# A change to a kernel

A Trainium2 kernel in Tile for eight cores. Each change is traced through the code before it is run; then its result is given, and at the end why.

## The inputs

From the reference program:

~~~python
kernel_name = 'mk_flamingo_gated_d1_seqx_r4_3b7e6b'
~~~

The reference program's inputs, by name, type and shape, before any split over the cores:

~~~text
x: bfloat16 [32, 112, 256]
ctx_1024: bfloat16 [32, 375, 256]
g_xattn: bfloat16 [1]
g_ffn: bfloat16 [1]
L0_xattn_Wq: bfloat16 [256, 256]
L0_xattn_bq: bfloat16 [256]
L0_xattn_Wk: bfloat16 [256, 256]
L0_xattn_bk: bfloat16 [256]
L0_xattn_Wv: bfloat16 [256, 256]
L0_xattn_bv: bfloat16 [256]
L0_xattn_Wo: bfloat16 [256, 256]
L0_xattn_bo: bfloat16 [256]
L0_ffn_w_router: bfloat16 [8, 256]
L0_ffn_w1: bfloat16 [8, 256, 352]
L0_ffn_w2: bfloat16 [8, 352, 256]
L0_ffn_w3: bfloat16 [8, 256, 352]
~~~

## The kernel

This version passes the check below.

~~~python
from concourse import bass, mybir
from concourse.kernels.custom_comms.operand import get_peer_info
from concourse.libnrt import PhysicalAddress, logical_to_physical_core_id
F32 = mybir.dt.float32
BF = mybir.dt.bfloat16
F16 = mybir.dt.float16
I32 = mybir.dt.int32
AF = mybir.ActivationFunctionType
OP = mybir.AluOpType
ET = mybir.EngineType
NB, T, D, KT, KP = 4, 112, 256, 3, 125
E, H = 8, 352
def input_shard_spec():
    c = ("core_a", "core_b", "hbm")
    return {"x": (c, None, None), "ctx_1024": (c, None, None)}
def kernel(tc, ins, outs):
    nc = tc.nc
    x, ctx, out = ins["x"], ins["ctx_1024"], outs[0]
    p = "L0_xattn_"
    with (
        tc.sbuf_pool(name="const", bufs=1) as cst,
        tc.sbuf_pool(name="big", bufs=1) as big,
        tc.sbuf_pool(name="work", bufs=2) as wk,
        tc.sbuf_pool(name="small", bufs=4) as sw,
        tc.psum_pool(name="psS", bufs=2) as psS,
        tc.psum_pool(name="psO", bufs=1) as psO,
        tc.psum_pool(name="psM", bufs=3) as psM,
        tc.manual_schedule(engines={ET.PE, ET.Activation, ET.DVE, ET.Pool, ET.SP}),
    ):
        x_sb = big.tile([T, NB, D], BF, name="x_sb")
        ctx_sb = [big.tile([KP, KT, D], BF, name=f"ctx_sb{b}") for b in range(NB)]
        W = {n: cst.tile([128, 2, D], BF, name=n) for n in ("Wk", "Wq", "Wv", "Wo")}
        rows = cst.tile([1, 3, D], BF, name="rows")
        grow = cst.tile([1, 2], BF, name="grow")
        wr_sb = cst.tile([E, D], BF, name="wr_sb")
        w1 = cst.tile([128, E * 2 * H + 32], BF, name="w1")
        w3 = cst.tile([128, E * 2 * H + 32], BF, name="w3")
        w2 = cst.tile([128, E, 3, D], BF, name="w2")
        def load_w(q, n):
            q.dma_start(out=W[n][:], in_=ins[p + n].rearrange("(k p) c -> p k c", p=128))
        def load_ctx(q, b):
            q.dma_start(out=ctx_sb[b][:], in_=ctx[b].rearrange("(p k) d -> p k d", k=KT))
        def load_row(q, dst, n):
            q.dma_start(out=dst, in_=ins[n].rearrange("(o c) -> o c", o=1))
        load_ctx(nc.sync, 0)
        nc.scalar.dma_start(out=x_sb[:, 0], in_=x[0])
        load_w(nc.sync, "Wk")
        load_row(nc.scalar, rows[:, 0], p + "bq")
        load_w(nc.scalar, "Wq")
        load_w(nc.sync, "Wv")
        nc.sync.dma_start(out=x_sb[:, 1:], in_=x[1:].rearrange("b t d -> t b d"))
        load_ctx(nc.sync, 1)
        load_row(nc.sync, grow[:, 0:1], "g_xattn")
        load_row(nc.sync, grow[:, 1:2], "g_ffn")
        load_row(nc.sync, rows[:, 1], p + "bv")
        load_row(nc.sync, rows[:, 2], p + "bo")
        load_w(nc.sync, "Wo")
        nc.sync.dma_start(out=wr_sb[:], in_=ins["L0_ffn_w_router"][:, :])
        load_ctx(nc.sync, 2)
        load_ctx(nc.sync, 3)
        for e0 in range(0, E, 2):
            es = slice(e0, e0 + 2)
            for w, n in ((w1, "L0_ffn_w1"), (w3, "L0_ffn_w3")):
                nc.sync.dma_start(out=w[:, e0 * 2 * H:(e0 + 2) * 2 * H].rearrange("p (e k h) -> p e k h", e=2, k=2),
                                  in_=ins[n][es].rearrange("e (k p) h -> p e k h", p=128))
            if e0 % 4 == 0:
                e4 = slice(e0, e0 + 4)
                for k in range(2):
                    nc.sync.dma_start(out=w2[:, e4, k], in_=ins["L0_ffn_w2"][e4, k * 128:(k + 1) * 128].rearrange("e p c -> p e c"))
                nc.sync.dma_start(out=w2[:96, e4, 2], in_=ins["L0_ffn_w2"][e4, 256:352].rearrange("e p c -> p e c"))
        idb = cst.tile([128, 128], BF, name="idb")
        nc.gpsimd.memset(idb[:], 0.0)
        nc.gpsimd.affine_select(out=idb[:], in_=idb[:], compare_op=OP.not_equal, fill=1.0, base=0,
                                pattern=[[-1, 128]], channel_multiplier=1)
        pi = cst.tile([128, 1], I32, name="pi")
        nc.gpsimd.iota(pi[:], pattern=[[0, 1]], base=0, channel_multiplier=1)
        onesb = cst.tile([1, 128], BF, name="onesb")
        nc.vector.memset(onesb[:], 1.0)
        onesh = cst.tile([1, T], F16, name="onesh")
        nc.vector.memset(onesh[:], 1.0)
        mhalf = cst.tile([T, NB], F32, name="mhalf")
        nc.vector.memset(mhalf[:], -0.5)
        zb = cst.tile([128, 128], BF, name="zb")
        nc.vector.memset(zb[:], 0.0)
        ebase = cst.tile([T, E], F32, name="ebase")
        nc.vector.memset(ebase[:], 2.718281828459045)
        warm = cst.tile([T, 2], F32, name="warm")
        nc.scalar.activation(warm[:], mhalf[:, :2], AF.Exp)
        ctxT = big.tile([128, 2, NB, KT, 128], BF, name="ctxT")
        nc.vector.memset(ctxT[:, :, :, :, KP:], 0.0)
        idh = cst.tile([128, 128], F16, name="idh")
        nc.vector.tensor_copy(idh[:], idb[:])
        nc.vector.tensor_scalar(pi[:], pi[:], 4, 3, OP.arith_shift_right, OP.bitwise_and)
        msk = cst.tile([128, 4], F32, name="msk")
        for v in range(4):
            nc.vector.tensor_scalar(msk[:, v:v + 1], pi[:], float(v), 0.25, OP.is_equal, OP.mult)
        mk4 = cst.tile([128, 4, T], F16, name="mk4")
        nc.vector.tensor_copy(mk4[:], msk[:].unsqueeze(2).broadcast_to([128, 4, T]))
        kT = big.tile([128, 2, NB, KT, 128], BF, name="kT")
        V = big.tile([128, NB, KT, 16, 17], BF, name="V")
        qm = big.tile([128, NB, 2, 4, T], F16, name="qm")
        P = [[big.tile([128, 16 * T + 16], BF, name=f"P{i}{k}") for k in range(KT)] for i in range(2)]
        xb = big.tile([T, NB, D], F32, name="xb")
        x1 = big.tile([T, NB, D], F32, name="x1")
        xfT = big.tile([128, 2, NB, T], F16, name="xfT")
        gate = big.tile([T, NB, E], F32, name="gate")
        wrT = cst.tile([128, 2, E], BF, name="wrT")
        mine = [big.tile([T, D], BF, name=f"mine{b}") for b in range(NB)]
        cols = cst.tile([128, 2], F32, name="cols")
        tg = cst.tile([128, 2], F32, name="tg")
        live = {}
        def ln_stats(src, tag):
            st = wk.tile([T, 6], F32, name="st" + tag)
            mv = wk.tile([T, 2], F32, name="mv" + tag)
            nc.vector.bn_stats(st[:], src)
            nc.vector.bn_aggr(mv[:], st[:])
            rs = wk.tile([T, 1], F32, name="rs" + tag)
            nc.gpsimd.tensor_scalar(rs[:], mv[:, 1:2], 1e-5, None, OP.add)
            nc.gpsimd.tensor_tensor(rs[:], rs[:], mhalf[:, :1], OP.pow)
            return mv, rs
        def ln_apply(eng, dst, src, mv, rs):
            eng.tensor_scalar(dst, src, mv[:, 0:1], rs[:, 0:1], OP.subtract, OP.mult)
        def q_ln(b):
            live["ln1", b] = ln_stats(x_sb[:, b], "a")
        def q_apply(b):
            mv, rs = live["ln1", b]
            xn = wk.tile([T, D], F16, name="xn")
            ln_apply(nc.vector, xn[:], x_sb[:, b], mv, rs)
            live["xn", b] = xn
        def q_tr(b):
            xp = psM.tile([128, 2, T], F16, name="m")
            for k in range(2):
                nc.tensor.transpose(xp[:, k], live["xn", b][:, k * 128:(k + 1) * 128], idh[:T, :T])
            xnT = wk.tile([128, 2, T], F16, name="xnT")
            nc.vector.tensor_copy(xnT[:], xp[:])
            live["xnT", b] = xnT
        def q_proj(b, gs, act=False):
            qp = psM.tile([128, 2, T], F32, name="m")
            q = wk.tile([128, 2, T], F16, name="q")
            for g in gs:
                for k in range(2):
                    nc.tensor.matmul(qp[:, g], lhsT=W["Wq"][:, k, g * 128:(g + 1) * 128], rhs=live["xnT", b][:, k],
                                     start=k == 0 and g == gs[0], stop=k == 1, skip_group_check=True)
            for g in gs:
                if act:
                    nc.scalar.activation(q[:, g], qp[:, g], AF.Identity, bias=cols[:, g:g + 1])
                else:
                    nc.vector.tensor_scalar(q[:, g], qp[:, g], cols[:, g:g + 1], None, OP.add)
            for g in gs:
                nc.vector.tensor_tensor(qm[:, b, g], q[:, g].unsqueeze(1).broadcast_to([128, 4, T]), mk4[:], OP.mult)
        def ctx_tr(b, k, act=False):
            cp = psM.tile([128, KT, 128], BF, name="m")
            for t in range(KT):
                nc.tensor.transpose(cp[:, t, :KP], ctx_sb[b][:, t, k * 128:(k + 1) * 128], idb[:KP, :KP])
            if act:
                nc.scalar.activation(ctxT[:, k, b, :, :KP], cp[:, :, :KP], AF.Copy)
            else:
                nc.vector.tensor_copy(ctxT[:, k, b, :, :KP], cp[:, :, :KP])
        def k_proj(b, g, act=False):
            kp = psM.tile([128, KT, 128], F32, name="m")
            for k in range(2):
                nc.tensor.matmul(kp[:], lhsT=W["Wk"][:, k, g * 128:(g + 1) * 128], rhs=ctxT[:, k, b], start=k == 0, stop=k == 1)
            if act:
                nc.scalar.activation(kT[:, g, b], kp[:], AF.Copy)
            else:
                nc.vector.tensor_copy(kT[:, g, b], kp[:])
        def v_proj(b, t):
            vp = psM.tile([128, 16, 16], F32, name="m")
            for k in range(2):
                nc.tensor.matmul(vp[:], lhsT=ctxT[:, k, b, t], rhs=W["Wv"][:, k], start=k == 0, stop=k == 1)
            nc.scalar.activation(V[:, b, t, :, :16], vp[:], AF.Copy)
        def scores(b, t, g):
            s = psS.tile([128, 2, 512], F32, name="s")
            for r in range(2):
                rr = slice(r * 64, r * 64 + 64)
                nc.tensor.matmul(s[:, r, :4 * T], lhsT=kT[rr, g, b, t], rhs=qm[rr, b, g], start=True, stop=True)
            nc.scalar.activation(
                P[b % 2][t][:, g * 8 * T:(g + 1) * 8 * T].rearrange("p (r c) -> p r c", r=2),
                s[:, :, :4 * T], AF.Exp)
        def av(b, t):
            if t == 0:
                live["o", b] = psO.tile([128, 16, 17], F32, name="o")
            o = live["o", b]
            for h in range(16):
                nc.tensor.matmul(o[:, h], lhsT=P[b % 2][t][:KP, h * T:h * T + 128], rhs=V[:KP, b, t, h],
                                 start=(t == 0 and h == 0), stop=t == KT - 1, skip_group_check=True)
            if t == KT - 1:
                rs = sw.tile([T, 16, 1], F32, name="rs")
                nc.vector.reciprocal(rs[:], o[:T, :, 16:17])
                on = wk.tile([T, 16, 16], F16, name="on")
                nc.vector.tensor_tensor(on[:], o[:T, :, :16], rs[:].broadcast_to([T, 16, 16]), OP.mult)
                live["on", b] = on
        def o_tr(b):
            onf = live["on", b][:].rearrange("p h d -> p (h d)")
            op = psM.tile([128, 2, T], F16, name="m")
            for k in range(2):
                nc.tensor.transpose(op[:, k], onf[:, k * 128:(k + 1) * 128], idh[:T, :T])
            oT = wk.tile([128, 2, T], F16, name="oT")
            nc.vector.tensor_copy(oT[:], op[:])
            live["oT", b] = oT
        def o_proj(b):
            oT = live["oT", b]
            ap = psM.tile([T, D], F32, name="m")
            for k in range(2):
                nc.tensor.matmul(ap[:], lhsT=oT[:, k], rhs=W["Wo"][:, k], start=k == 0, stop=k == 1)
            nc.vector.scalar_tensor_tensor(x1[:, b], ap[:], tg[:T, 0:1], xb[:, b], OP.mult, OP.add)
            mv, rs = ln_stats(x1[:, b], "b")
            xf = wk.tile([T, D], F16, name="xf")
            ln_apply(nc.gpsimd, xf[:], x1[:, b], mv, rs)
            live["xf", b] = xf
        def xf_tr(b):
            fp = psM.tile([128, 2, T], F16, name="m")
            for k in range(2):
                nc.tensor.transpose(fp[:, k], live["xf", b][:, k * 128:(k + 1) * 128], idh[:T, :T])
            nc.vector.tensor_copy(xfT[:, :, b], fp[:])
        def router(b):
            lp = psM.tile([T, E], F32, name="m")
            for k in range(2):
                nc.tensor.matmul(lp[:], lhsT=xfT[:, k, b], rhs=wrT[:, k], start=k == 0, stop=k == 1)
            l = sw.tile([T, E], F32, name="l")
            nc.vector.tensor_copy(l[:], lp[:])
            m8 = sw.tile([T, 8], F32, name="m8")
            nc.vector.max(m8[:], l[:])
            ex = sw.tile([T, E], F32, name="ex")
            nc.vector.tensor_scalar(ex[:], l[:], m8[:, 0:1], None, OP.subtract)
            nc.gpsimd.tensor_tensor(ex[:], ebase[:], ex[:], OP.pow)
            live["r", b] = l, m8, ex
        def gates(b):
            l, m8, ex = live["r", b]
            sm = sw.tile([T, 1], F32, name="sm")
            nc.vector.reduce_sum(sm[:], ex[:], axis=mybir.AxisListType.X)
            nc.vector.reciprocal(sm[:], sm[:])
            nc.vector.scalar_tensor_tensor(ex[:], l[:], m8[:, 1:2], ex[:], OP.is_ge, OP.mult)
            nc.vector.tensor_scalar(gate[:, b], ex[:], sm[:], tg[:T, 1:2], OP.mult, OP.mult)
        wp = psS.tile([128, 2, 512], F32, name="s")
        for i in range(24):
            nc.tensor.matmul(wp[:, 0, :128], lhsT=zb[:], rhs=zb[:], start=True, stop=True)
        q_ln(0)
        for i in range(2):
            for k in range(KT):
                nc.gpsimd.memset(P[i][k][:, 16 * T:], 0.0)
        nc.gpsimd.memset(V[:, :, :, :, 16:17], 1.0)
        nc.gpsimd.memset(w1[:, E * 2 * H:], 0.0)
        nc.gpsimd.memset(w3[:, E * 2 * H:], 0.0)
        ctx_tr(0, 0)
        ctx_tr(0, 1, act=True)
        q_apply(0)
        cp = psO.tile([128, 2], F32, name="o")
        for i in range(2):
            nc.tensor.matmul(cp[:, i:i + 1], lhsT=rows[:, 0, i * 128:(i + 1) * 128], rhs=onesb[:, :1],
                             start=i == 0, stop=True, skip_group_check=True)
        nc.vector.tensor_copy(cols[:], cp[:])
        q_tr(0)
        k_proj(0, 0, act=True)
        q_proj(0, (0,), act=True)
        k_proj(0, 1, act=True)
        q_proj(0, (1,), act=False)
        def once(i):
            if i == 4:
                gp = psM.tile([128, 2], F32, name="m")
                nc.tensor.matmul(gp[:], lhsT=onesb[:], rhs=grow[:], start=True, stop=True)
                nc.scalar.activation(tg[:], gp[:], AF.Tanh)
            elif i == 5:
                bvc = psM.tile([128, 2], F32, name="m")
                for k in range(2):
                    nc.tensor.matmul(bvc[:, k:k + 1], lhsT=rows[:, 1, k * 128:(k + 1) * 128], rhs=onesb[:, :1],
                                     start=k == 0, stop=True, skip_group_check=True)
                bvs = cst.tile([128, 2], BF, name="bvs")
                nc.vector.tensor_copy(bvs[:], bvc[:])
                live["bvs"] = bvs
            elif i == 6:
                bvs = live["bvs"]
                bp = psM.tile([1, D], F32, name="m")
                for k in range(2):
                    nc.tensor.matmul(bp[:], lhsT=bvs[:, k:k + 1], rhs=W["Wo"][:, k], start=k == 0, stop=k == 1)
                brow = cst.tile([1, D], F16, name="brow")
                nc.vector.tensor_tensor(brow[:], bp[:], rows[:, 2], OP.add)
                live["brow"] = brow
            elif i == 7:
                bb = psM.tile([T, D], F32, name="m")
                nc.tensor.matmul(bb[:], lhsT=onesh[:], rhs=live["brow"][:], start=True, stop=True)
                bbs = cst.tile([T, D], F32, name="bbs")
                nc.vector.tensor_scalar(bbs[:], bb[:], tg[:T, 0:1], None, OP.mult)
                live["bbs"] = bbs
            elif i == 8:
                wrp = psM.tile([128, 2, E], BF, name="m")
                for k in range(2):
                    nc.tensor.transpose(wrp[:, k], wr_sb[:, k * 128:(k + 1) * 128], idb[:E, :E])
                nc.vector.tensor_copy(wrT[:], wrp[:])
            if i in (8, 9, 14, 20):
                b = (8, 9, 14, 20).index(i)
                nc.gpsimd.tensor_tensor(xb[:, b], live["bbs"][:], x_sb[:, b], OP.add)
        for b in range(NB):
            for j in range(6):
                nxt = b + 1 < NB
                scores(b, j // 2, j % 2)
                if j < 3:
                    v_proj(b, j)
                if j in (1, 3, 5) and (b or j > 1):
                    av(*((b - 1, 2) if j == 1 else (b, j // 2 - 1)))
                if j == 0:
                    if nxt:
                        q_ln(b + 1)
                        ctx_tr(b + 1, 0)
                elif j == 1:
                    if nxt:
                        q_apply(b + 1)
                    if b > 1:
                        xf_tr(b - 2)
                elif j == 2:
                    if nxt:
                        ctx_tr(b + 1, 1)
                        q_tr(b + 1)
                    if b > 1:
                        router(b - 2)
                elif j == 3:
                    if b:
                        o_tr(b - 1)
                    if nxt:
                        q_proj(b + 1, (0, 1))
                elif j == 4:
                    if nxt:
                        k_proj(b + 1, 0)
                    if b:
                        o_proj(b - 1)
                else:
                    if nxt:
                        k_proj(b + 1, 1)
                    if b > 1:
                        gates(b - 2)
                once(6 * b + j)
        def up(ps, w, e, m, rhs, start):
            for k in range(2):
                c = (e * 2 + k) * H + m * 128
                nc.tensor.matmul(ps, lhsT=w[:, c:c + 128], rhs=rhs[:, k], start=start and k == 0, stop=k == 1, skip_group_check=True)
        def act_mul(s, j, n, tag):
            sl = sw.tile([128, j, n], BF, name="sl" + tag)
            hs = sw.tile([128, j, n], BF, name="hs" + tag)
            return sl, hs
        def pair(parts, bs):
            n = len(bs) * T
            rhs = xfT[:, :, bs[0]:bs[0] + len(bs)]
            s = psS.tile([128, 2, 512], F32, name="s")
            for i, (e, m) in enumerate(parts):
                up(s[:, i, :n], w1, e, m, rhs, True)
                up(s[:, i, n:2 * n], w3, e, m, rhs, False)
            sl, hs = act_mul(s, 2, n, "a")
            nc.scalar.activation(sl[:], s[:, :, :n], AF.Silu)
            nc.vector.tensor_tensor(hs[:], s[:, :, n:2 * n], sl[:], OP.mult)
            return hs
        def single(e, b):
            s = psS.tile([128, 2, 512], F32, name="s")
            for i, w in enumerate((w1, w3)):
                for m in range(3):
                    up(s[:, i, m * T:(m + 1) * T], w, e, m, xfT[:, :, b], m == 0)
            sl, hs = act_mul(s, 3, T, "b")
            nc.scalar.activation(sl[:].rearrange("p m t -> p (m t)"), s[:, 0, :3 * T], AF.Silu)
            nc.vector.tensor_tensor(hs[:].rearrange("p m t -> p (m t)"), s[:, 1, :3 * T], sl[:].rearrange("p m t -> p (m t)"), OP.mult)
            return hs
        def down(y, e, lhs, start):
            for m in range(3):
                mw = min(128, H - m * 128)
                nc.tensor.matmul(y, lhsT=lhs[m][:mw], rhs=w2[:mw, e, m], start=m == 0 and start, stop=m == 2, skip_group_check=True)
        def accumulate(y, e, b):
            dst = mine[b][:] if e == E - 1 else x1[:, b]
            nc.vector.scalar_tensor_tensor(dst, y, gate[:, b, e:e + 1], x1[:, b], OP.mult, OP.add)
        def project(e, bs, chunks):
            y = psM.tile([T, 2, D], F32, name="m")
            for i, b in enumerate(bs):
                down(y[:, i], e, [c[:, i * T:(i + 1) * T] for c in chunks], i == 0)
            for i, b in enumerate(bs):
                accumulate(y[:, i], e, b)
        def project1(e, b, hs):
            y = psM.tile([T, D], F32, name="m")
            down(y[:], e, [hs[:, m] for m in range(3)], True)
            accumulate(y[:], e, b)
        jobs = []
        for bs in ([0, 1], [2, 3]):
            for e in range(0, E if bs[0] == 0 else E - 2, 2):
                jobs += [([(e, 0), (e, 1)], bs), ([(e, 2), (e + 1, 2)], bs), ([(e + 1, 0), (e + 1, 1)], bs)]
        jobs += [(E - 2, 2), (E - 1, 2), (E - 2, 3), (E - 1, 3)]
        done = []
        def flush(i):
            if isinstance(jobs[i][0], int):
                project1(*jobs[i], done[i])
                return
            (e, m), _ = jobs[i][0]
            if m == 2:
                project(e, jobs[i][1], [done[i - 1][:, 0], done[i - 1][:, 1], done[i][:, 0]])
            elif e % 2:
                project(e, jobs[i][1], [done[i][:, 0], done[i][:, 1], done[i - 1][:, 1]])
        av(3, 2)
        tail = {1: [lambda: o_tr(3)], 2: [lambda: xf_tr(2)], 3: [lambda: o_proj(3)], 4: [lambda: router(2)],
                6: [lambda: gates(2)], 7: [lambda: xf_tr(3)], 8: [lambda: router(3)], 10: [lambda: gates(3)]}
        for i, (a, bs) in enumerate(jobs):
            done.append(single(a, bs) if isinstance(a, int) else pair(a, bs))
            for f in tail.get(i, ()):
                f()
            if i > 1:
                flush(i - 2)
        flush(len(jobs) - 2)
        flush(len(jobs) - 1)
        every = [big.tile([T, 8, D], BF, name=f"every{b}") for b in range(NB)]
        o = out.rearrange("(r b) t d -> b t r d", r=8)
        with tc.collective(replica_groups=[list(range(8))], shared_outs=[t[:] for t in every], sems=NB) as cc:
            for arm in tc.SwitchCoreId([ET.Pool, ET.SP]):
                rank = arm.logical % 8
                base = arm.logical - rank
                def address(r):
                    return PhysicalAddress.from_phys(logical_to_physical_core_id(base + r, arm.node_id_4), arm.pa.node_id)
                if rank:
                    peer = get_peer_info(arm.pa, address(0))
                    for b in range(NB):
                        cc.remote_dma(every[b][:, rank], mine[b][:], remote_sem=cc.sems[b], pid=peer.peer_pid,
                                      routing_id=peer.peer_routing_id, dma_engine_mask=peer.peer_dma_mask)
                else:
                    cc.wait_entry_barrier(synchronizes=[t[:] for t in every])
                    total = sum(bin(get_peer_info(address(r), arm.pa).peer_dma_mask).count("1") for r in range(1, 8))
                    for b in range(NB):
                        cc.wait_inc(cc.sems[b], total, acquire=[every[b][:]])
                        nc.sync.dma_start(out=o[b, :, 0], in_=mine[b][:])
                        nc.sync.dma_start(out=o[b, :, 1:], in_=every[b][:, 1:])
~~~

## The check

Each version is built for the chip and then run in the instruction-level simulator with its race detector on. The run must end, and the outputs must be finite and agree with the reference within bounds. A version can fail by a data race, a semaphore race, a deadlock, NaN or inf, wrong values, a read of memory that it has not written, or a refusal by the build. The simulator fills memory that was never written with NaN and refuses most reads of bytes that still belong to an earlier tile. Tile gives a tile its slot at its first write; tiles of one tag take their slots in the order in which the code first writes them, while other ready work may be reordered; a deadlock over slots is found when the kernel is built.

## Change 1, to the kernel above

~~~diff
--- before.py
+++ after.py
@@ -22,6 +22,7 @@
         tc.sbuf_pool(name="big", bufs=1) as big,
         tc.sbuf_pool(name="work", bufs=2) as wk,
         tc.sbuf_pool(name="small", bufs=4) as sw,
+        tc.sbuf_pool(name="fallback", bufs=2) as fb,
         tc.psum_pool(name="psS", bufs=2) as psS,
         tc.psum_pool(name="psO", bufs=1) as psO,
         tc.psum_pool(name="psM", bufs=3) as psM,
@@ -100,6 +101,10 @@
         V = big.tile([128, NB, KT, 16, 17], BF, name="V")
         qm = big.tile([128, NB, 2, 4, T], F16, name="qm")
         P = [[big.tile([128, 16 * T + 16], BF, name=f"P{i}{k}") for k in range(KT)] for i in range(2)]
+        ssum = big.tile([T, NB, 16], F32, name="ssum")
+        bad = [cst.tile([1, 1], I32, name=f"bad{i}") for i in range(2)]
+        onesc = cst.tile([T, 1], BF, name="onesc")
+        nc.gpsimd.memset(onesc[:], 1.0)
         xb = big.tile([T, NB, D], F32, name="xb")
         x1 = big.tile([T, NB, D], F32, name="x1")
         xfT = big.tile([128, 2, NB, T], F16, name="xfT")
@@ -186,7 +191,8 @@
                                  start=(t == 0 and h == 0), stop=t == KT - 1, skip_group_check=True)
             if t == KT - 1:
                 rs = sw.tile([T, 16, 1], F32, name="rs")
-                nc.vector.reciprocal(rs[:], o[:T, :, 16:17])
+                nc.vector.tensor_copy(ssum[:, b], o[:T, :, 16])
+                nc.vector.reciprocal(rs[:], ssum[:, b].unsqueeze(2))
                 on = wk.tile([T, 16, 16], F16, name="on")
                 nc.vector.tensor_tensor(on[:], o[:T, :, :16], rs[:].broadcast_to([T, 16, 16]), OP.mult)
                 live["on", b] = on
@@ -232,6 +238,62 @@
             nc.vector.reciprocal(sm[:], sm[:])
             nc.vector.scalar_tensor_tensor(ex[:], l[:], m8[:, 1:2], ex[:], OP.is_ge, OP.mult)
             nc.vector.tensor_scalar(gate[:, b], ex[:], sm[:], tg[:T, 1:2], OP.mult, OP.mult)
+        def check_sums(i):
+            ok = sw.tile([T, 2, 16], F32, name="ok")
+            okb = sw.tile([T, 2, 16], BF, name="okb")
+            sl = ssum[:, 2 * i:2 * i + 2]
+            nc.gpsimd.tensor_scalar(ok[:], sl, 1e-15, None, OP.is_ge)
+            live["ok", i] = okb
+            hi = sw.tile([T, 2, 16], F32, name="hi")
+            nc.gpsimd.tensor_scalar(hi[:], sl, 1e25, None, OP.is_le)
+            nc.gpsimd.tensor_tensor(okb[:], ok[:], hi[:], OP.mult)
+        def check_count(i):
+            cp = psM.tile([1, 32], F32, name="m")
+            nc.tensor.matmul(cp[:], lhsT=onesc[:], rhs=live["ok", i][:].rearrange("p b h -> p (b h)"), start=True, stop=True)
+            cnt = sw.tile([1, 1], F32, name="cnt")
+            nc.vector.reduce_sum(cnt[:], cp[:], axis=mybir.AxisListType.X)
+            nc.vector.tensor_scalar(bad[i][:], cnt[:], float(T * 32), None, OP.not_equal)
+        def exact(i):
+            nonlocal wk, sw
+            kept, wk, sw = (wk, sw), fb, fb
+            v_bad = nc.values_load(bad[i][:], engines=(ET.PE, ET.Activation, ET.DVE, ET.Pool, ET.SP), min_val=0, max_val=1)
+            with tc.If(v_bad != 0):
+                for b in (2 * i, 2 * i + 1):
+                    on = wk.tile([T, 16, 16], F16, name="on")
+                    live["on", b] = on
+                    for g in range(2):
+                        with tc.For_i(0, 4, 1) as v:
+                            qc = wk.tile([128, 1, T], F16, name="qc")
+                            nc.vector.tensor_copy(qc[:], qm[:, b, g, bass.ds(v, 1)])
+                            for r in range(2):
+                                rr = slice(64 * r, 64 * r + 64)
+                                h = g * 8 + r * 4 + v
+                                vh = wk.tile([KP, KT, 1, 17], BF, name="vh")
+                                nc.vector.tensor_copy(vh[:], V[:KP, b, :, bass.ds(h, 1)])
+                                sp = psM.tile([T, KT, KP], F32, name="m")
+                                nc.tensor.matmul(sp[:], lhsT=qc[rr, 0], rhs=kT[rr, g, b, :, :KP], start=True, stop=True)
+                                mx = sw.tile([T, 1], F32, name="mx")
+                                nc.vector.reduce_max(mx[:], sp[:].rearrange("p k c -> p (k c)"), axis=mybir.AxisListType.X)
+                                nc.vector.tensor_scalar(mx[:], mx[:], -1.0, None, OP.mult)
+                                pe = wk.tile([T, KT, KP], BF, name="pe")
+                                nc.scalar.activation(pe[:], sp[:], AF.Exp, bias=mx[:])
+                                tp = psM.tile([KP, KT, 128], BF, name="m")
+                                for t in range(KT):
+                                    nc.tensor.transpose(tp[:, t, :T], pe[:, t], idb[:T, :T])
+                                pT = wk.tile([KP, KT, T], BF, name="pT")
+                                nc.vector.tensor_copy(pT[:], tp[:, :, :T])
+                                op = psM.tile([T, 17], F32, name="m")
+                                for t in range(KT):
+                                    nc.tensor.matmul(op[:], lhsT=pT[:, t], rhs=vh[:, t, 0], start=t == 0, stop=t == KT - 1)
+                                rc = sw.tile([T, 1], F32, name="rc")
+                                nc.vector.reciprocal(rc[:], op[:, 16:17])
+                                nc.vector.tensor_scalar(on[:, bass.ds(h, 1)], op[:, :16].unsqueeze(1), rc[:], None, OP.mult)
+                    o_tr(b)
+                    o_proj(b)
+                    xf_tr(b)
+                    router(b)
+                    gates(b)
+            wk, sw = kept
         wp = psS.tile([128, 2, 512], F32, name="s")
         for i in range(24):
             nc.tensor.matmul(wp[:, 0, :128], lhsT=zb[:], rhs=zb[:], start=True, stop=True)
@@ -323,7 +385,11 @@
                         k_proj(b + 1, 0)
                     if b:
                         o_proj(b - 1)
+                    if b == 2:
+                        check_sums(0)
                 else:
+                    if b == 3:
+                        check_count(0)
                     if nxt:
                         k_proj(b + 1, 1)
                     if b > 1:
@@ -389,9 +455,11 @@
                 project(e, jobs[i][1], [done[i - 1][:, 0], done[i - 1][:, 1], done[i][:, 0]])
             elif e % 2:
                 project(e, jobs[i][1], [done[i][:, 0], done[i][:, 1], done[i - 1][:, 1]])
+        exact(0)
         av(3, 2)
-        tail = {1: [lambda: o_tr(3)], 2: [lambda: xf_tr(2)], 3: [lambda: o_proj(3)], 4: [lambda: router(2)],
-                6: [lambda: gates(2)], 7: [lambda: xf_tr(3)], 8: [lambda: router(3)], 10: [lambda: gates(3)]}
+        tail = {1: [lambda: o_tr(3)], 2: [lambda: xf_tr(2), lambda: check_sums(1)], 3: [lambda: o_proj(3)], 4: [lambda: router(2)],
+                6: [lambda: gates(2)], 7: [lambda: xf_tr(3)], 8: [lambda: router(3)], 9: [lambda: check_count(1)], 10: [lambda: gates(3)],
+                11: [lambda: exact(1)]}
         for i, (a, bs) in enumerate(jobs):
             done.append(single(a, bs) if isinstance(a, int) else pair(a, bs))
             for f in tail.get(i, ()):
~~~

### Trace

1. Hunks in order.
   - Pool `fb`, bufs=2.
   - `ssum` [112,4,16] F32, `bad0`/`bad1` [1,1] I32, and `onesc` [112,1] BF with its Pool memset.
   - `av`: column 16 of `o` goes to `ssum[:, b]`, and the reciprocal reads that copy.
   - New `check_sums`, `check_count` and `exact`, using tags ok, okb, hi, cnt, one psM tag "m" tile per count, and fb tiles.
   - Calls `check_sums(0)` at b=2 j=4 and `check_count(0)` at b=3 j=5.
   - `exact(0)` before `av(3, 2)`; `tail` gains `check_sums(1)` at 2, `check_count(1)` at 9 and `exact(1)` at 11.

2. `nc.vector.tensor_copy(ssum[:, b], o[:T, :, 16])`: both sides are [112,16], one PSUM input, F32 SBUF output. Then `rs` [112,16,1] is read from `ssum[:, b].unsqueeze(2)` of the same shape. The two are consecutive DVE instructions with a read after a write. The Trainium skill's VectorE page warns that the pipeline drain does not make this safe without a semaphore; here `ssum` is a tracked tile, so Tile emits the wait. The value equals the former operand.

3. Are all `ssum` columns written before they are read? `av(0,2)` runs at b=1 j=1, `av(1,2)` at b=2 j=1, and `check_sums(0)` reads `ssum[:, 0:2]` at b=2 j=4. `av(2,2)` runs at b=3 j=1, `av(3,2)` after the loop, and `check_sums(1)` at tail 2. Every column precedes its reader.

4. `check_sums`: Pool operands `ok`, `hi`, `okb`, `sl` are all SBUF, so the PSUM ban does not touch them. Shapes are [112,2,16]. `okb` holds 0 or 1, exact in bf16. Nothing accumulates in bf16.

5. `check_count`: K=112, lhsT [112,1], rhs [112,32], output [1,32] F32 = 128 bytes in one bank, `start=True, stop=True`. `onesc` is filled by Pool at setup. Each column sums to at most 112, and the total 112·32 = 3584 equals `float(T * 32)`. `not_equal` gives 0 into I32 `bad[i]`. The `okb` of group 0 is made at b=2 j=4 and consumed at b=3 j=5; only one more `okb` is allocated later, with four slots.

6. Can the extra psM tile close a slot cycle? There are three slots. At b=3 j=5 the preceding psM tiles come from `o_tr(2)` at j=3 and `o_proj(2)` at j=4, all evacuated by DVE instructions written earlier. `cp` is evacuated by the `reduce_sum` written right after its matmul. At tail 9 the sequence is `cp`, then `flush(7)`, again each reader following its tile. Every wait points backwards in the code, so no cycle forms.

7. Will the branch be taken on the check's data? The denominators are sums of 375 exponentials of scaled scores, compared with 1e-15 and 1e25. The actual inputs are not printed. The passing code normalises by these sums without subtracting a maximum, in bf16 P, and agrees with the reference; sums that far out are unlikely. Both paths still need to be right, and the body must build.

8. `exact(0)` scope: `nonlocal wk, sw` refers to names bound by the `with` in `kernel`, which the helper closures share; during the body `o_tr`, `o_proj`, `router`, `gates` and `ln_stats` draw from `fb`. `wk, sw = kept` restores them. At that point `live["xf", 2]` from `o_proj(2)` sits in wk's "xf" slot, still to be read at tail 2; the body's `xf` goes to fb, so it is not displaced.

9. `exact(0)` interrupts an open accumulation: `live["o", 3]` has had t=0 and t=1, and t=2 comes after. The Trainium skill's PSUM page says `first_mm` clears bits over its own 2 KiB bank and written quadrants only. The body's matmuls write psM tiles; `o` is in psO, a different bank. The partial sum and its bits stay.

10. Body, first trip g=0, v=0, r=0: `qc` [128,1,112] from `qm[:, b, 0, ds(0,1)]`; h=0; `vh` [125,3,1,17] = `V[:KP, b, :, ds(0,1)]`. `sp` is 375·4 = 1500 bytes, one bank. lhsT `qc[0:64, 0]`, rhs `kT[0:64, 0, b, :, :125]`, both starting at partition 0, with F16 against BF, both non-fp32. Middle trip g=0, v=2, r=1: h=6, rows 64:128. Last g=1, v=3, r=1: h=15, inside 16. The mask `(p >> 4) & 3 == v` plus row half r selects 16-row group r·4+v, matching P's layout g·8T + r·4T + v·T.

11. `pe` [112,3,125] is exp with bias `mx` negated, [112,1] F32. Transposes give `tp[:, t, :T]` [125,112] BF from BF with `idb[:T, :T]`; t offsets are 256 bytes, count 112 even, so the pairwise write stays aligned. `op` [112,17] accumulates t=0..2 with `start` only at t=0. `vh` column 16 holds ones, so `op[:, 16:17]` is the sum. Output `on[:, ds(h,1)]` [112,1,16] matches the unsqueezed input. psM use is three tiles per r, each read before the third following tile.

12. `on` is created outside `For_i` but first written inside it, then read by `o_tr` after both loops. Does its slot survive the back edge? A release depends on all accessors, and `o_tr` is one. How the builder places a first write within a dynamic loop for a tile that outlives it is not shown; the code order itself gives a write before the read, 16 heads over g, v, r. This stays an unproved place, not a fault.

13. Rewrites in the body: `o_proj(b)` writes `x1[:, b]` from `xb`, then `xfT` and `gate`. For b=0,1 the first rows read by experts come from job 0, after `exact(0)`. For b=2,3: jobs 0–11 carry `[0, 1]`, job 12 is the first with `[2, 3]`, and `exact(1)` runs in trip 11 after `gates(3)` at 10. No accumulation into `x1[:, 2]` or `x1[:, 3]` has begun.

14. `values_load` loads `bad[i]` on all five engines, and all take the same branch. Pool and SP are among them, so the collective's later engines see consistent flow. Tile orders the load after DVE's write of `bad[i]`. The For_i barriers inside the branch involve all engines, which all enter it.

15. Space: fb sums to roughly 3.5 KiB per buffer set, `ssum` is 256 bytes; the kernel's printed tiles total near 145 KiB of about 208. PSUM stays at 4+1+3 banks.

16. Weighing: no fault follows from the printed lines. The riskiest new access is the conditional rewrite of `x1`, `xfT` and `gate` for b=2,3, closed by `11: [lambda: exact(1)]` coming before job 12. Residual risk is a build refusal around `on` or the branch under manual scheduling. The forecast is a pass.

Verdict before the run: it passes the check (chance of passing: 72 in 100).

### Result

The version passed the check.

## Why change 1 passed

A near version deadlocked:

~~~text
concourse.bass_interp.DeadlockException: Deadlock detected!
Tile xf_1040 (needed by I-906, BassTileConditionalBlock from kernel.py::257) is waiting for a slot of tag 'xf' (without tag= or offset=, a tile's tag is its name) of pool 'work' (bufs=2); only 1 of that tag's slots is held (by xf_861), but this control-flow block can't start until as many are free as its body uses.
If the tiles on a line above must be live at the same time, raise bufs= for their tag or give some of them another tag.
Core 0, ins I-1215, InstMatmult from kernel.py::189 deadlocked waiting for instruction I-906, BassTileConditionalBlock from kernel.py::257 to start in instruction I-1215
[cut]
~~~

From that version to this one:

~~~diff
--- before.py
+++ after.py
@@ -23,4 +23,5 @@
         tc.sbuf_pool(name="work", bufs=2) as wk,
         tc.sbuf_pool(name="small", bufs=4) as sw,
+        tc.sbuf_pool(name="fallback", bufs=2) as fb,
         tc.psum_pool(name="psS", bufs=2) as psS,
         tc.psum_pool(name="psO", bufs=1) as psO,
@@ -254,5 +255,7 @@
             nc.vector.tensor_scalar(bad[i][:], cnt[:], float(T * 32), None, OP.not_equal)
         def exact(i):
-            v_bad = nc.values_load(bad[i][:], engines=(ET.PE, ET.Activation, ET.DVE, ET.Pool), min_val=0, max_val=1)
+            nonlocal wk, sw
+            kept, wk, sw = (wk, sw), fb, fb
+            v_bad = nc.values_load(bad[i][:], engines=(ET.PE, ET.Activation, ET.DVE, ET.Pool, ET.SP), min_val=0, max_val=1)
             with tc.If(v_bad != 0):
                 for b in (2 * i, 2 * i + 1):
@@ -291,4 +294,5 @@
                     router(b)
                     gates(b)
+            wk, sw = kept
         wp = psS.tile([128, 2, 512], F32, name="s")
         for i in range(24):
~~~

The tightest place is `exact(0)`, which stands between `o_proj(2)` (b=3, j=4) and its reader `xf_tr(2)` (tail entry 2). `o_proj(2)` leaves `live["xf", 2]` in one of the two 'xf' slots of pool 'work'.

The body of `with tc.If(v_bad != 0):` calls `o_proj` for b=0 and b=1, so it uses two `xf` tiles. The message gives the deciding rule: a control-flow block can't start until as many slots of a tag are free as its body uses.

In the near version those tiles came from 'work' with bufs=2. One slot was held by `xf_861`, likely the tile of `o_proj(2)`, whose release needs a reader written after the block. The block I-906 could not start, and the matmul I-1215, likely one of `av(3, 2)`, waited behind it.

The line `kept, wk, sw = (wk, sw), fb, fb` draws the body's SBUF tiles from `fb`, where two 'xf' slots are free, and `wk, sw = kept` restores the pools. The same diff adds `ET.SP` to `values_load`; the message does not mention it, and its effect alone is not run. Whether the check's data takes the branch is not shown.

On a chip. No chip run of this version is shown, and a pass in the simulator leaves that open.

The trace in hindsight. Step 8 decided it: it names `live["xf", 2]`, its reader at tail 2 and the move to `fb`. It frames the danger as displacement; it does not state that the block needs two free 'xf' slots at once, so the deadlock itself was left unsaid. Step 16 ranked the `x1`, `xfT` and `gate` rewrite as riskiest instead.

Recounts agree: jobs 0–11 use `[0, 1]`, h runs 0, 6, 15 at the trips chosen, and 112·32 = 3584.

Steps 12 and 16 left the build of `on` and the branch open; the pass settles that the build accepts them. Step 7 rested on inputs that are not printed, so the branch body's values remain unproved by this run.

To carry over. When a conditional block is added under Tile, count for each pool tag how many slots its body uses (its tiles, but at most `bufs`, since this body writes more than three psM 'm' tiles and still passed), and compare that with the slots not held by tiles that the body does not use and whose last use is written after the block.
